# A change to a kernel

A Trainium2 kernel in raw Bass. Each change is traced through the code before it is run; then its result is given, and at the end why.

## The inputs

From the reference program:

~~~python
kernel_name = 'mk_cond_resid_d4_seqx_r8_8ac655'
~~~

The reference program's inputs, by name, type and shape:

~~~text
x: float32 [8, 128, 512]
condB_coeff: float32 [8]
itok_B_0_2: int32 [8]
itok_B_14_62: int32 [8]
itok_B_3_7: int32 [8]
mask_Bx4096x4096_ik1: int32 [8, 512, 512]
L0_cond_W: float32 [512, 512]
L0_cond_b: float32 [512]
L1_cond_W: float32 [512, 512]
L1_cond_lora_A: float32 [5, 512, 32]
L1_cond_lora_B_w: float32 [512, 32]
L2_cond_W: float32 [512, 512]
L2_cond_b: float32 [512]
L2_cond_lora_A: float32 [64, 512, 16]
L2_cond_lora_B: float32 [64, 512, 16]
L3_cond_A: float32 [8, 512, 16]
L3_cond_B: float32 [8, 16, 512]
~~~

## The kernel

This version passes the check below.

~~~python
from contextlib import ExitStack
import concourse.bass as bass
from concourse import mybir
P = 128
F32 = mybir.dt.float32
F32R = mybir.dt.float32r
I32 = mybir.dt.int32
ALU = mybir.AluOpType
ACT = mybir.ActivationFunctionType
def lora_stack_kernel(nc, x, coeff, idx1, idx2, idx3, mask, w0, b0, w1, a1, b1, w2, b2, a2, bm2, a3, bm3, consts, out):
    B, S, D = x.shape
    C = D // P
    NPAIR = B // 2
    R1 = a1.shape[2]
    R2 = a2.shape[2]
    R3 = bm3.shape[1]
    Q = 4
    SCALE1, SCALE2 = 0.5, 2.0
    W2B = 2 * S
    assert S == P and R1 * Q == P and 2 * R2 * Q == P and 2 * R3 * Q == P
    groups = [("x", 0), ("x", 1)] + [("w0", c) for c in range(C)]
    groups += [("w1", 0), ("w1", 1), ("x1", 0), ("w1", 2), ("w1", 3), ("b1", 0), ("x1", 1)]
    FIRST = len(groups)
    for p in range(NPAIR):
        more = p + 1 < NPAIR
        fill1 = [[("x", 2 * p + 2)] * more, [("b2", p)], [("a3", p)], [("b3", p)]]
        fill2 = [[("x1", 2 * p + 2)] * more, [("x", 2 * p + 3)] * more, [], []]
        for o in range(C):
            groups += fill1[o] + [("w2", o)] * (p == 0)
        for o in range(C):
            groups += fill2[o]
        groups += [("x1", 2 * p + 3)] * more
    number = {g: n for n, g in enumerate(groups)}
    slot = [n % (4 if n < FIRST else 2) for n in range(len(groups))]
    last_user = [max([m for m in range(n) if slot[m] == slot[n]], default=None) for n in range(len(groups))]
    split_number = {g: n for n, g in enumerate([g for g in groups if g[0] != "w0"])}
    low_number = {(layer, p): 3 * p + layer - 1 for p in range(NPAIR) for layer in (1, 2, 3)}
    raws = [("w", 0), ("m", 0), ("m", 1), ("w", 1), ("w", 2)] + [("m", b) for b in range(2, B)]
    RAW = 4
    raw_number = {g: n for n, g in enumerate(raws)}
    with ExitStack() as ctx:
        def sb(name, shape, dt=F32):
            return ctx.enter_context(nc.sbuf_tensor(name, shape, dt))
        def ps(name, shape):
            return ctx.enter_context(nc.psum_tensor(name, shape, F32))
        def sem(name):
            return ctx.enter_context(nc.semaphore(name))
        ident = sb("ident", [P, P])[:, :]
        pairmask = sb("pairmask", [P, W2B])[:, :]
        ident_r = sb("ident_r", [P, P], F32R)
        idx_sb = sb("idx_sb", [1, 3 * B], I32)
        coeff_sb = sb("coeff_sb", [P, B])
        coeff2 = sb("coeff2", [P, B])
        ncoeff = sb("ncoeff", [P, B])
        xsum = sb("xsum", [P, B])
        b0_sb = sb("b0_sb", [P, D])
        b2_sb = sb("b2_sb", [P, C])
        junk = sb("junk", [P, D], mybir.dt.bfloat16)
        raw = [sb(f"raw{i}", [P, C, D]) for i in range(RAW)]
        x_in = [sb(f"x_in{i}", [P, 2, D]) for i in range(2)]
        a1_in = sb("a1_in", [P, C, 4, R1])
        a2_in = sb("a2_in", [P, C, 4, R2])
        bm2_in = sb("bm2_in", [P, C, 4, R2])
        a3_in = sb("a3_in", [P, C, 4, R3])
        bm3_in = sb("bm3_in", [2 * R3, 2, D])
        b1_in = sb("b1_in", [P, C, R1])
        turn_b = sb("turn_b", [P, C, Q, 2 * R2])
        turn_a = sb("turn_a", [P, C, Q, 2 * R3])
        w0t = sb("w0t", [P, C, D])
        w1t = [sb(f"w1t_{s}", [P, C, D], F32R) for s in ("hi", "lo")]
        w2t = [sb(f"w2t_{s}", [P, C, D], F32R) for s in ("hi", "lo")]
        e_hi_sb = [sb(f"e_hi{i}", [P, C, D], F32R) for i in range(2)]
        e_sum_sb = [sb(f"e_sum{i}", [P, C, D]) for i in range(2)]
        e_lo_sb = [sb(f"e_lo{i}", [P, C, D], F32R) for i in range(2)]
        xt = [[sb(f"xt{i}_{s}", [P, C, S], F32R) for s in ("hi", "lo")] for i in range(2)]
        x1_sb = [sb(f"x1_{i}", [P, D]) for i in range(2)]
        x1t = [sb(f"x1t_{s}", [P, C, W2B], F32R) for s in ("hi", "lo")]
        x2t = [sb(f"x2t_{s}", [P, C, W2B], F32R) for s in ("hi", "lo")]
        x3t = [sb(f"x3t_{s}", [P, C, W2B], F32R) for s in ("hi", "lo")]
        a1_st = sb("a1_st", [P, C, 2, Q, R1], F32R)
        a2_st = sb("a2_st", [P, C, Q, 2 * R2], F32R)
        b3_st = sb("b3_st", [P, C, Q, 2 * R3], F32R)
        b1_st = sb("b1_st", [P, D], F32R)
        b2_st = sb("b2_st", [P, D], F32R)
        a3_st = sb("a3_st", [P, D], F32R)
        low_sb = sb("low_sb", [P, W2B], F32R)
        out_sb = [sb(f"out_sb{i}", [P, D]) for i in range(2)]
        ps_a = [ps(f"ps_a{i}", [P, D]) for i in range(2)]
        ps_lt = [ps(f"ps_l{i}", [P, C, P]) for i in range(2)]
        ps_t = [ps(f"ps_t{i}", [P, C, P]) for i in range(2)] + ps_lt
        ps_l = [t[:, :, :].rearrange("p c q -> p (c q)")[:, 0:W2B] for t in ps_lt]
        ps_low = ps("ps_low", [P, D])
        ps_o = ps("ps_o", [P, D])
        ident_in = sem("ident_in")
        pairmask_in = sem("pairmask_in")
        coeff_in = sem("coeff_in")
        bias_in = sem("bias_in")
        idx_in = sem("idx_in")
        raw_in = [[sem(f"raw{i}_in{h}") for h in range(2)] for i in range(RAW)]
        x_arrived = [sem(f"x_arrived{i}") for i in range(2)]
        b1_arrived = sem("b1_arrived")
        picked = [sem(f"picked{p}") for p in range(NPAIR)]
        diag_added = [sem(f"diag{k}_added") for k in range(3)]
        ident_ready = sem("ident_ready")
        coeff_ready = sem("coeff_ready")
        staged = sem("staged")
        a1_hi = sem("a1_hi")
        a2_hi = sem("a2_hi")
        a1_done = sem("a1_done")
        a2_done = sem("a2_done")
        xsum_done = sem("xsum_done")
        tr_ready = sem("tr_ready")
        tr_hi = sem("tr_hi")
        tr_done = sem("tr_done")
        e_sum = sem("e_sum")
        e_hi = sem("e_hi")
        e_lo = [sem("e_lo_dve"), sem("e_lo_pool")]
        a_ready = sem("a_ready")
        x1_done = sem("x1_done")
        low_ready = sem("low_ready")
        low_hi = sem("low_hi")
        low_done = sem("low_done")
        l_ready = sem("l_ready")
        l_hi = sem("l_hi")
        l_done = sem("l_done")
        o_ready = sem("o_ready")
        o_done = sem("o_done")
        out_sent = [sem(f"out_sent{i}") for i in range(2)]
        block = ctx.enter_context(nc.Block())
        @block.sync
        def _(sp):
            def load_raw(kind, n):
                i = raw_number[kind, n]
                if i >= RAW:
                    was, m = raws[i - RAW]
                    if was == "m":
                        sp.wait_ge(e_sum, 2 * m + 2)
                    else:
                        sp.wait_ge(tr_ready, number[f"w{m}", C - 1] + 1)
                if kind == "w":
                    src, dst = (w0, w1, w2)[n], raw[i % RAW][:, :, :]
                else:
                    src, dst = mask[n], raw[i % RAW][:, :, :].bitcast(I32)
                for h in range(2):
                    part = slice(2 * h, 2 * h + 2)
                    sp.dma_start(dst[:, part, :], src.rearrange("(c p) n -> p c n", p=P)[:, part, :])\
                      .then_inc(raw_in[i % RAW][h], 16)
            def load_x(p):
                if p >= 2:
                    sp.wait_ge(tr_ready, number["x", 2 * p - 3] + 1)
                    sp.wait_ge(xsum_done, 2 * p - 2)
                sp.dma_start(x_in[p % 2][:, :, :],
                             x[2 * p:2 * p + 2].rearrange("b s d -> s b d")).then_inc(x_arrived[p % 2], 16)
            def pick(p):
                if p >= 2:
                    sp.wait_ge(tr_ready, number["b3", p - 2] + 1)
                    sp.wait_ge(staged, 2 * p - 1)
                    sp.wait_ge(a1_done, 2 * p - 2)
                    sp.wait_ge(a2_done, p - 1)
                for b in (2 * p, 2 * p + 1):
                    def index(k, n):
                        return sp.value_load(idx_sb[0:1, k * B + b:k * B + b + 1], min_val=0, max_val=n - 1)
                    i1 = index(0, a1.shape[0])
                    sp.dma_start(a1_in[:, :, b % 4, :],
                                 a1[bass.ds(i1, 1)].rearrange("l (c p) r -> p (l c) r", p=P)).then_inc(picked[p], 16)
                    i2 = index(1, a2.shape[0])
                    sp.dma_start(a2_in[:, :, b % 4, :],
                                 a2[bass.ds(i2, 1)].rearrange("l (c p) r -> p (l c) r", p=P)).then_inc(picked[p], 16)
                    sp.dma_start(bm2_in[:, :, b % 4, :],
                                 bm2[bass.ds(i2, 1)].rearrange("l (p c) r -> p (l c) r", p=P)).then_inc(picked[p], 16)
                    i3 = index(2, a3.shape[0])
                    sp.dma_start(a3_in[:, :, b % 4, :],
                                 a3[bass.ds(i3, 1)].rearrange("l (p c) r -> p (l c) r", p=P)).then_inc(picked[p], 16)
                    sp.dma_start(bm3_in[R3 * (b % 2):R3 * (b % 2) + R3, p % 2, :],
                                 bm3[bass.ds(i3, 1)].rearrange("l r i -> (l r) i")).then_inc(picked[p], 16)
            sp.dma_start(ident, consts[:, 0:P]).then_inc(ident_in, 16)
            load_x(0)
            load_raw("w", 0)
            load_raw("m", 0)
            for k, src in enumerate((idx1, idx2, idx3)):
                sp.dma_start(idx_sb[0:1, k * B:(k + 1) * B], src.rearrange("(a n) -> a n", a=1)).then_inc(idx_in, 16)
            load_raw("m", 1)
            load_raw("w", 1)
            sp.dma_start(b1_in[:, :, :], b1.rearrange("(p c) r -> p c r", p=P)).then_inc(b1_arrived, 16)
            sp.wait_ge(idx_in, 48)
            pick(0)
            load_raw("w", 2)
            load_x(1)
            load_raw("m", 2)
            pick(1)
            load_raw("m", 3)
            for p in range(NPAIR):
                if p + 2 < NPAIR:
                    load_x(p + 2)
                    load_raw("m", 2 * p + 4)
                    pick(p + 2)
                    load_raw("m", 2 * p + 5)
                for b in (2 * p, 2 * p + 1):
                    sp.wait_ge(o_done, b + 1)
                    sp.dma_start(out[b], out_sb[b % 2][:, :]).then_inc(out_sent[b % 2], 16)
            for i in range(2):
                sp.wait_ge(out_sent[i], 16 * NPAIR)
        @block.gpsimd
        def _(pool):
            def diagonal(k):
                i = raw_number["w", k]
                for c in range(C):
                    if c % 2 == 0:
                        pool.wait_ge(raw_in[i % RAW][c // 2], 16 * (i // RAW + 1))
                    d = raw[i % RAW][:, c, c * P:(c + 1) * P]
                    nc.gpsimd.tensor_tensor(d, d, ident, ALU.add).then_inc(diag_added[k], 1)
            def e_rest(b):
                pool.wait_ge(e_hi, 2 * b + 2)
                part = slice(C // 2, C)
                nc.gpsimd.tensor_tensor(e_lo_sb[b % 2][:, part, :], e_sum_sb[b % 2][:, part, :],
                                        e_hi_sb[b % 2][:, part, :].bitcast(F32), ALU.subtract).then_inc(e_lo[1], 1)
            def a1_rest(p):
                for b in range(2):
                    pool.wait_ge(a1_hi, 2 * p + b + 1)
                    nc.gpsimd.tensor_tensor(a1_st[:, :, b, Q - 1, :], a1_in[:, :, p % 2 * 2 + b, :],
                                            a1_st[:, :, b, 0, :].bitcast(F32), ALU.subtract).then_inc(a1_done, 1)
            def a2_rest(p):
                pool.wait_ge(a2_hi, p + 1)
                src = a2_in[:, :, p % 2 * 2:p % 2 * 2 + 2, :].rearrange("p c b r -> p c (b r)")
                nc.gpsimd.tensor_tensor(a2_st[:, :, Q - 1, :], src, a2_st[:, :, 0, :].bitcast(F32),
                                        ALU.subtract).then_inc(a2_done, 1)
            pool.dma_start(coeff_sb[:, :], coeff.partition_broadcast(P)).then_inc(coeff_in, 16)
            pool.wait_ge(raw_in[raw_number["m", 0]][1], 16)
            pool.dma_start(pairmask, consts[:, P:P + W2B]).then_inc(pairmask_in, 16)
            pool.dma_start(b0_sb[:, :], b0.partition_broadcast(P)).then_inc(bias_in, 16)
            pool.dma_start(b2_sb[:, :], b2.rearrange("(c p) -> p c", p=P),
                           allow_slow_non_contiguous=True).then_inc(bias_in, 16)
            pool.wait_ge(ident_in, 16)
            e_rest(0)
            e_rest(1)
            a1_rest(0)
            diagonal(2)
            a2_rest(0)
            e_rest(2)
            for p in range(NPAIR - 1):
                e_rest(2 * p + 3)
                a1_rest(p + 1)
                if 2 * p + 4 < B:
                    e_rest(2 * p + 4)
                a2_rest(p + 1)
        @block.tensor
        def _(pe):
            def group(g, blocks):
                n = number[g]
                was = last_user[n]
                if was is not None:
                    if groups[was][0] == "w0":
                        pe.wait_ge(tr_hi, was + 1)
                    else:
                        pe.wait_ge(tr_done, split_number[groups[was]] + 1)
                for m, cols, src in blocks:
                    last = pe.transpose(ps_t[slot[n]][0:m, cols[0], 0:cols[1]], src, ident[0:cols[1], 0:cols[1]])
                last.then_inc(tr_ready, 1)
            def x_turn(b):
                pe.wait_ge(x_arrived[b // 2 % 2], 16 * (b // 4 + 1))
                group(("x", b), [(P, (c, P), x_in[b // 2 % 2][:, b % 2, c * P:(c + 1) * P]) for c in range(C)])
            def w_turn(k, c):
                r = raw[raw_number["w", k] % RAW]
                if c == 0:
                    for h in range(2):
                        pe.wait_ge(raw_in[raw_number["w", k] % RAW][h], 16 * (raw_number["w", k] // RAW + 1))
                pe.wait_ge(diag_added[k], c + 1)
                group((f"w{k}", c), [(P, (o, P), r[:, o, c * P:(c + 1) * P]) for o in range(C)])
            def x1_turn(b):
                pe.wait_ge(x1_done, b + 1)
                group(("x1", b), [(P, (c, P), x1_sb[b % 2][:, c * P:(c + 1) * P]) for c in range(C)])
            def columns_turn(name, p, src):
                pe.wait_ge(staged, {"b1": 1, "b2": 2 * p + 2, "a3": 2 * p + 3}[name])
                group((name, p), [(P, (c, P), src[:, c, :, :]) for c in range(C)])
            def b3_turn(p):
                pe.wait_ge(picked[p], 16 * 10)
                group(("b3", p), [(P, (c, 2 * R3), bm3_in[:, p % 2, c * P:(c + 1) * P]) for c in range(C)])
            def natural(b, fill=None):
                pe.wait_ge(tr_done, split_number["x", b] + 1)
                if b >= 2:
                    pe.wait_ge(x1_done, b - 1)
                if b % 2 == 0 and b >= 4:
                    pe.wait_ge(o_done, b - 2)
                xh, xl = xt[b % 2]
                eh, el = e_hi_sb[b % 2], e_lo_sb[b % 2]
                for c in range(C):
                    if c % 2 == 0:
                        pe.wait_ge(e_hi, 2 * b + c // 2 + 1)
                    pe.matmul(ps_a[b % 2][:, :], xh[:, c, :], eh[:, c, :], start=(c == 0), stop=False)
                    pe.matmul(ps_a[b % 2][:, :], xl[:, c, :], eh[:, c, :], start=False, stop=False)
                if fill:
                    fill()
                for c in range(C):
                    if c % 2 == 0:
                        pe.wait_ge(e_lo[c // 2], b + 1)
                    last = pe.matmul(ps_a[b % 2][:, :], xh[:, c, :], el[:, c, :], start=False, stop=(c == C - 1))
                last.then_inc(a_ready, 1)
            def low(layer, p, src, stack):
                n = low_number[layer, p]
                if n:
                    pe.wait_ge(low_done, n)
                if layer == 1:
                    for b in range(2):
                        if b == 1:
                            pe.wait_ge(tr_done, split_number["x1", 2 * p + 1] + 1)
                        for c in range(C):
                            for s in range(2):
                                last = pe.matmul(ps_low[:, b * S:(b + 1) * S], stack[:, c, b, :, :],
                                                 src[s][:, c, b * S:b * S + S],
                                                 start=(c == 0 and s == 0), stop=(c == C - 1 and s == 1))
                else:
                    for c in range(C):
                        pe.wait_ge(l_done, 8 * p + 4 * (layer - 2) + c + 1)
                        for s in range(2):
                            last = pe.matmul(ps_low[:, 0:W2B], stack[:, c, :, :], src[s][:, c, :],
                                             start=(c == 0 and s == 0), stop=(c == C - 1 and s == 1))
                last.then_inc(low_ready, 1)
            def turned(layer, p, src, w, second, fill):
                f = 2 * p + layer - 1
                for o in range(C):
                    if 4 * f + o >= 2:
                        pe.wait_ge(l_done, 4 * f + o - 1)
                    cols = slice(o * P, (o + 1) * P)
                    for c in range(C):
                        pe.matmul(ps_l[o % 2], w[0][:, c, cols], src[0][:, c, :], start=(c == 0), stop=False)
                        pe.matmul(ps_l[o % 2], w[0][:, c, cols], src[1][:, c, :], start=False, stop=False)
                        pe.matmul(ps_l[o % 2], w[1][:, c, cols], src[0][:, c, :], start=False, stop=False)
                    if o == 0:
                        pe.wait_ge(low_done, low_number[layer, p] + 1)
                    pe.matmul(ps_l[o % 2], second[:, cols], low_sb[:, :], start=False, stop=True)\
                        .then_inc(l_ready, 1)
                    fill(o)
            def layer1(p):
                def fill(o):
                    if o == 0 and p + 1 < NPAIR:
                        x_turn(2 * p + 2)
                    if o == 1:
                        columns_turn("b2", p, turn_b)
                    if o == 2:
                        columns_turn("a3", p, turn_a)
                    if o == 3:
                        b3_turn(p)
                    if p == 0:
                        w_turn(2, o)
                pe.wait_ge(tr_done, split_number["x1", 2 * p] + 1)
                pe.wait_ge(a1_done, 2 * p + 2)
                low(1, p, x1t, a1_st)
                turned(1, p, x1t, w1t, b1_st, fill)
            def layer2(p):
                def fill(o):
                    if o == 0 and p + 1 < NPAIR:
                        x1_turn(2 * p + 2)
                    if o == 1 and p + 1 < NPAIR:
                        x_turn(2 * p + 3)
                pe.wait_ge(tr_done, split_number["b3", p] + 1)
                if p == 0:
                    pe.wait_ge(tr_done, split_number["w2", C - 1] + 1)
                pe.wait_ge(a2_done, p + 1)
                low(2, p, x2t, a2_st)
                turned(2, p, x2t, w2t, b2_st, fill)
            def layer3(p):
                low(3, p, x3t, b3_st)
                banks = (ps_o, ps_a[0])
                if p:
                    pe.wait_ge(o_done, 2 * p)
                pe.wait_ge(x1_done, min(2 * p + 3, B))
                for b in range(2):
                    for c in range(C):
                        for s in range(2):
                            pe.matmul(banks[b][:, c * P:(c + 1) * P], x3t[s][:, c, b * S:(b + 1) * S], ident_r[:, :],
                                      start=(c == 0 and s == 0), stop=False, skip_group_check=True)
                if p + 1 < NPAIR:
                    x1_turn(2 * p + 3)
                pe.wait_ge(low_done, low_number[3, p] + 1)
                for b in range(2):
                    pe.matmul(banks[b][:, :], low_sb[:, b * S:(b + 1) * S], a3_st[:, :], start=False, stop=True,
                              skip_group_check=True).then_inc(o_ready, 1)
            pe.wait_ge(ident_in, 16)
            x_turn(0)
            x_turn(1)
            for c in range(C):
                w_turn(0, c)
            natural(0)
            def fill():
                w_turn(1, 0)
                w_turn(1, 1)
                x1_turn(0)
                w_turn(1, 2)
            natural(1, fill)
            w_turn(1, 3)
            columns_turn("b1", 0, turn_b)
            x1_turn(1)
            pe.wait_ge(ident_ready, 1)
            for p in range(NPAIR):
                layer1(p)
                if p + 1 < NPAIR:
                    natural(2 * p + 2)
                layer2(p)
                if p + 1 < NPAIR:
                    natural(2 * p + 3)
                layer3(p)
        @block.scalar
        def _(act):
            def round_group(g, dst, view=None, scale=1.0):
                act.wait_ge(tr_ready, number[g] + 1)
                src = ps_t[slot[number[g]]][:, :, :] if view is None else view(ps_t[slot[number[g]]])
                act.activation(dst, src, ACT.Copy, scale=scale).then_inc(tr_hi, 1)
            def x_sum(b):
                act.wait_ge(x_arrived[b // 2 % 2], 16 * (b // 4 + 1))
                act.wait_ge(coeff_ready, 2)
                if b:
                    act.wait_ge(xsum_done, b)
                act.activation(junk[:, :], x_in[b // 2 % 2][:, b % 2, :], ACT.Copy, scale=ncoeff[:, b:b + 1],
                               accum_out=xsum[:, b:b + 1]).then_inc(xsum_done, 1)
            def x_round(b):
                if b >= 2:
                    act.wait_ge(a_ready, b - 1)
                round_group(("x", b), xt[b % 2][0][:, :, :])
            def e_round(b, h):
                act.wait_ge(e_sum, 2 * b + h + 1)
                if b >= 2:
                    act.wait_ge(a_ready, b - 1)
                part = slice(2 * h, 2 * h + 2)
                act.activation(e_hi_sb[b % 2][:, part, :], e_sum_sb[b % 2][:, part, :], ACT.Copy).then_inc(e_hi, 1)
            def x1_round(b):
                round_group(("x1", b), x1t[0][:, :, (b % 2) * S:(b % 2 + 1) * S])
            def natural_order(t):
                return t[:, :, :].rearrange("k c q -> k q c")
            def b2_round(p):
                round_group(("b2", p), b2_st[:, :].rearrange("k (q c) -> k q c", c=C), natural_order, SCALE2)
            def a3_round(p):
                round_group(("a3", p), a3_st[:, :].rearrange("k (q c) -> k q c", c=C), natural_order)
            def b3_round(p):
                round_group(("b3", p), b3_st[:, :, 0:Q - 1, :],
                            lambda t: t[:, :, 0:2 * R3].unsqueeze(2).broadcast_to([P, C, Q - 1, 2 * R3]))
            def block_round(layer, p, o):
                act.wait_ge(l_ready, 8 * p + 4 * (layer - 1) + o + 1)
                if layer == 1:
                    act.activation(x2t[0][:, o, :], ps_l[o % 2], ACT.Copy).then_inc(l_hi, 1)
                else:
                    act.activation(x3t[0][:, o, :], ps_l[o % 2], ACT.Identity, bias=b2_sb[:, o:o + 1])\
                       .then_inc(l_hi, 1)
            def outs(p):
                for b in range(2):
                    act.wait_ge(o_ready, 2 * p + b + 1)
                    if p:
                        act.wait_ge(out_sent[b], 16 * p)
                    act.activation(out_sb[b][:, :], (ps_o, ps_a[0])[b][:, :], ACT.Copy).then_inc(o_done, 1)
            def stage(dst, src, last_group):
                if last_group:
                    act.wait_ge(tr_ready, number[last_group] + 1)
                act.activation(dst[:, :, :, :], src.unsqueeze(2).broadcast_to([P, C, Q, 2 * R2]), ACT.Copy)\
                   .then_inc(staged, 1)
            def pair_of(t, p):
                return t[:, :, p % 2 * 2:p % 2 * 2 + 2, :].rearrange("p c b r -> p c (b r)")
            def adapters_stage(p):
                act.wait_ge(picked[p], 16 * 10)
                stage(turn_b, pair_of(bm2_in, p), ("b2", p - 1) if p else ("b1", 0))
                stage(turn_a, pair_of(a3_in, p), ("a3", p - 1) if p else None)
            def a1_stack(p):
                act.wait_ge(picked[p], 16 * 10)
                if p:
                    act.wait_ge(low_ready, low_number[1, p - 1] + 1)
                for b in range(2):
                    act.activation(a1_st[:, :, b, 0:Q - 1, :],
                                   a1_in[:, :, p % 2 * 2 + b, :].unsqueeze(2).broadcast_to([P, C, Q - 1, R1]),
                                   ACT.Copy).then_inc(a1_hi, 1)
            def a2_stack(p):
                act.wait_ge(picked[p], 16 * 10)
                if p:
                    act.wait_ge(low_ready, low_number[2, p - 1] + 1)
                act.activation(a2_st[:, :, 0:Q - 1, :],
                               pair_of(a2_in, p).unsqueeze(2).broadcast_to([P, C, Q - 1, 2 * R2]),
                               ACT.Copy).then_inc(a2_hi, 1)
            act.wait_ge(ident_in, 16)
            act.activation(ident_r[:, :], ident, ACT.Copy).then_inc(ident_ready, 1)
            def w_round(k, w, c):
                round_group((f"w{k}", c), w[:, c, :].rearrange("p (o q) -> p o q", o=C))
            x_round(0)
            x_round(1)
            for c in range(C):
                w_round(0, w0t, c)
            for b in range(2):
                for h in range(2):
                    e_round(b, h)
                x_sum(b)
            act.wait_ge(b1_arrived, 16)
            stage(turn_b, b1_in[:, :, :], None)
            w_round(1, w1t[0], 0)
            w_round(1, w1t[0], 1)
            x1_round(0)
            w_round(1, w1t[0], 2)
            a1_stack(0)
            w_round(1, w1t[0], 3)
            round_group(("b1", 0), b1_st[:, :].rearrange("k (q c) -> k q c", c=C), natural_order, SCALE1)
            x1_round(1)
            adapters_stage(0)
            a2_stack(0)
            act.wait_ge(bias_in, 32)
            for p in range(NPAIR):
                more = p + 1 < NPAIR
                block_round(1, p, 0)
                if more:
                    x_round(2 * p + 2)
                if p == 0:
                    w_round(2, w2t[0], 0)
                block_round(1, p, 1)
                b2_round(p)
                if p == 0:
                    w_round(2, w2t[0], 1)
                    e_round(2, 0)
                elif more:
                    e_round(2 * p + 3, 0)
                block_round(1, p, 2)
                a3_round(p)
                if p == 0:
                    w_round(2, w2t[0], 2)
                    e_round(2, 1)
                block_round(1, p, 3)
                b3_round(p)
                if p == 0:
                    w_round(2, w2t[0], 3)
                elif more:
                    e_round(2 * p + 3, 1)
                if more:
                    x_sum(2 * p + 2)
                if p == 0:
                    e_round(3, 0)
                if more:
                    adapters_stage(p + 1)
                    a1_stack(p + 1)
                block_round(2, p, 0)
                if more:
                    x1_round(2 * p + 2)
                if p == 0:
                    e_round(3, 1)
                block_round(2, p, 1)
                if more:
                    x_round(2 * p + 3)
                if 0 < p and 2 * p + 4 < B:
                    e_round(2 * p + 4, 0)
                block_round(2, p, 2)
                block_round(2, p, 3)
                if p == 0:
                    e_round(4, 0)
                elif 2 * p + 4 < B:
                    e_round(2 * p + 4, 1)
                if more:
                    x_sum(2 * p + 3)
                    a2_stack(p + 1)
                    x1_round(2 * p + 3)
                outs(p)
                if p == 0:
                    e_round(4, 1)
        @block.vector
        def _(dve):
            def rest_group(g, dst, hi, view=None, scale=1.0):
                dve.wait_ge(tr_hi, number[g] + 1)
                src = ps_t[slot[number[g]]][:, :, :] if view is None else view(ps_t[slot[number[g]]])
                if scale == 1.0:
                    op = dve.tensor_tensor(dst, src, hi.bitcast(F32), ALU.subtract)
                else:
                    op = dve.scalar_tensor_tensor(dst, src, scale, hi.bitcast(F32), ALU.mult, ALU.subtract)
                op.then_inc(tr_done, 1)
            def x_rest(b):
                rest_group(("x", b), xt[b % 2][1][:, :, :], xt[b % 2][0][:, :, :])
            def e_build(b, h):
                i = raw_number["m", b]
                dve.wait_ge(raw_in[i % RAW][h], 16 * (i // RAW + 1))
                part = slice(2 * h, 2 * h + 2)
                if b >= 2:
                    dve.wait_ge(e_lo[h], b - 1)
                dve.scalar_tensor_tensor(e_sum_sb[b % 2][:, part, :], raw[i % RAW][:, part, :].bitcast(I32),
                                         coeff2[:, b:b + 1], w0t[:, part, :], ALU.mult, ALU.add).then_inc(e_sum, 1)
            def e_rest(b):
                dve.wait_ge(e_hi, 2 * b + 1)
                part = slice(0, C // 2)
                dve.tensor_tensor(e_lo_sb[b % 2][:, part, :], e_sum_sb[b % 2][:, part, :],
                                  e_hi_sb[b % 2][:, part, :].bitcast(F32), ALU.subtract).then_inc(e_lo[0], 1)
            def x1_take(b):
                dve.wait_ge(a_ready, b + 1)
                dve.wait_ge(xsum_done, b + 1)
                if b >= 2:
                    dve.wait_ge(tr_ready, number["x1", b - 2] + 1)
                dve.scalar_tensor_tensor(x1_sb[b % 2][:, :], ps_a[b % 2][:, :], xsum[:, b:b + 1], b0_sb[:, :],
                                         ALU.add, ALU.add).then_inc(x1_done, 1)
            def x1_rest(b):
                cols = slice((b % 2) * S, (b % 2 + 1) * S)
                rest_group(("x1", b), x1t[1][:, :, cols], x1t[0][:, :, cols])
            def natural_order(rows):
                return lambda t: t[rows, :, :].rearrange("k c q -> k q c")
            def third_rows(t, g, scale):
                rows = slice(2 * R1, 3 * R1)
                part = t[rows, :].rearrange("k (q c) -> k q c", c=C)
                rest_group(g, part, part, natural_order(rows), scale)
            def b3_rest(p):
                rest_group(("b3", p), b3_st[:, :, Q - 1, :], b3_st[:, :, 0, :], lambda t: t[:, :, 0:2 * R3])
            def low_take(layer, p):
                n = low_number[layer, p]
                dve.wait_ge(low_ready, n + 1)
                rows = slice(R1, 2 * R1)
                if layer == 1:
                    dve.tensor_copy(low_sb[:, :], ps_low[:, 0:W2B]).then_inc(low_hi, 1)
                    dve.wait_ge(low_hi, n + 1)
                    dve.tensor_tensor(low_sb[rows, :], ps_low[rows, 0:W2B], low_sb[rows, :].bitcast(F32),
                                      ALU.subtract).then_inc(low_done, 1)
                    return
                if n == 1:
                    dve.wait_ge(pairmask_in, 16)
                dve.tensor_tensor(low_sb[:, :], ps_low[:, 0:W2B], pairmask, ALU.mult).then_inc(low_hi, 1)
                dve.wait_ge(low_hi, n + 1)
                for b in range(2):
                    cols = slice(b * S, (b + 1) * S)
                    last = dve.scalar_tensor_tensor(low_sb[rows, cols], ps_low[rows, cols],
                                                    pairmask[rows, b * S:b * S + 1], low_sb[rows, cols].bitcast(F32),
                                                    ALU.mult, ALU.subtract)
                last.then_inc(low_done, 1)
            def block_rest(layer, p, o):
                dve.wait_ge(l_hi, 8 * p + 4 * (layer - 1) + o + 1)
                if layer == 1:
                    dve.tensor_tensor(x2t[1][:, o, :], ps_l[o % 2], x2t[0][:, o, :].bitcast(F32),
                                      ALU.subtract).then_inc(l_done, 1)
                else:
                    dve.scalar_tensor_tensor(x3t[1][:, o, :], ps_l[o % 2], b2_sb[:, o:o + 1],
                                             x3t[0][:, o, :].bitcast(F32), ALU.add, ALU.subtract).then_inc(l_done, 1)
            def w_rest(k, w, c):
                rest_group((f"w{k}", c), w[1][:, c, :].rearrange("p (o q) -> p o q", o=C),
                           w[0][:, c, :].rearrange("p (o q) -> p o q", o=C))
            def diagonal(k):
                i = raw_number["w", k]
                for c in range(C):
                    if c % 2 == 0:
                        dve.wait_ge(raw_in[i % RAW][c // 2], 16 * (i // RAW + 1))
                    d = raw[i % RAW][:, c, c * P:(c + 1) * P]
                    dve.tensor_tensor(d, d, ident, ALU.add).then_inc(diag_added[k], 1)
            dve.wait_ge(coeff_in, 16)
            dve.tensor_scalar(ncoeff[:, :], coeff_sb[:, :], -1.0, None, ALU.mult).then_inc(coeff_ready, 1)
            dve.tensor_scalar(coeff2[:, :], coeff_sb[:, :], 2.0, None, ALU.mult).then_inc(coeff_ready, 1)
            dve.wait_ge(coeff_ready, 2)
            dve.wait_ge(ident_in, 16)
            x_rest(0)
            diagonal(0)
            x_rest(1)
            for b in range(2):
                for h in range(2):
                    if b == 0:
                        dve.wait_ge(tr_hi, number["w0", 2 * h + 1] + 1)
                    e_build(b, h)
                e_rest(b)
            diagonal(1)
            dve.wait_ge(bias_in, 32)
            x1_take(0)
            w_rest(1, w1t, 0)
            w_rest(1, w1t, 1)
            x1_rest(0)
            x1_take(1)
            w_rest(1, w1t, 2)
            w_rest(1, w1t, 3)
            third_rows(b1_st, ("b1", 0), SCALE1)
            x1_rest(1)
            for p in range(NPAIR):
                more = p + 1 < NPAIR
                low_take(1, p)
                block_rest(1, p, 0)
                if more:
                    x_rest(2 * p + 2)
                if p == 0:
                    w_rest(2, w2t, 0)
                    e_build(2, 0)
                elif more:
                    e_build(2 * p + 3, 0)
                block_rest(1, p, 1)
                third_rows(b2_st, ("b2", p), SCALE2)
                if p == 0:
                    w_rest(2, w2t, 1)
                    e_build(2, 1)
                block_rest(1, p, 2)
                third_rows(a3_st, ("a3", p), 1.0)
                if p == 0:
                    w_rest(2, w2t, 2)
                    e_rest(2)
                elif more:
                    e_build(2 * p + 3, 1)
                block_rest(1, p, 3)
                b3_rest(p)
                if p == 0:
                    w_rest(2, w2t, 3)
                    e_build(3, 0)
                elif more:
                    e_rest(2 * p + 3)
                if more:
                    x1_take(2 * p + 2)
                low_take(2, p)
                if p == 0:
                    e_build(3, 1)
                block_rest(2, p, 0)
                if more:
                    x1_rest(2 * p + 2)
                if 0 < p and 2 * p + 4 < B:
                    e_build(2 * p + 4, 0)
                block_rest(2, p, 1)
                if more:
                    x_rest(2 * p + 3)
                if p == 0:
                    e_rest(3)
                block_rest(2, p, 2)
                if 0 < p and 2 * p + 4 < B:
                    e_build(2 * p + 4, 1)
                block_rest(2, p, 3)
                if p == 0:
                    e_build(4, 0)
                elif 2 * p + 4 < B:
                    e_rest(2 * p + 4)
                if more:
                    x1_take(2 * p + 3)
                low_take(3, p)
                if more:
                    x1_rest(2 * p + 3)
                if p == 0:
                    e_build(4, 1)
                    e_rest(4)
_INS = ["x", "condB_coeff", "itok_B_0_2", "itok_B_14_62", "itok_B_3_7", "mask_Bx4096x4096_ik1",
        "L0_cond_W", "L0_cond_b", "L1_cond_W", "L1_cond_lora_A", "L1_cond_lora_B_w",
        "L2_cond_W", "L2_cond_b", "L2_cond_lora_A", "L2_cond_lora_B", "L3_cond_A", "L3_cond_B"]
def kernel(**inputs):
    import numpy as _np
    import concourse.bacc as _bacc
    from concourse import mybir as _mybir
    from concourse.bass_utils import run_bass_kernel_spmd as _run
    nc = _bacc.Bacc("TRN2", target_bir_lowering=False, num_devices=1)
    arrays, args = {}, []
    for name in _INS:
        a = _np.ascontiguousarray(inputs[name])
        arrays[f"in_{name}_dram"] = a
        args.append(nc.dram_tensor(f"in_{name}_dram", a.shape, _mybir.dt.from_np(a.dtype), kind="ExternalInput").ap())
    rows, half = _np.arange(128) // 16 % 2, _np.arange(256) // 128
    consts = _np.concatenate([_np.eye(128, dtype=_np.float32),
                              (rows[:, None] == half[None, :]).astype(_np.float32)], axis=1)
    arrays["consts_dram"] = _np.ascontiguousarray(consts)
    args.append(nc.dram_tensor("consts_dram", consts.shape, _mybir.dt.float32, kind="ExternalInput").ap())
    args.append(nc.dram_tensor("out_dram", (8, 128, 512), _mybir.dt.float32, kind="ExternalOutput").ap())
    lora_stack_kernel(nc, *args)
    r = _run(nc, [arrays], core_ids=[0])
    return r.results[0]["out_dram"]
~~~

## The check

Each version is built for the chip and then run in the instruction-level simulator with its race detector on. The run must end, and the outputs must be finite and agree with the reference within bounds. A version can fail by a data race, a semaphore race, a deadlock, NaN or inf, wrong values, a read of memory that it has not written, or a refusal by the build. The simulator fills memory that was never written with NaN and refuses most reads of bytes that still belong to an earlier tile.

## Change 1, to the kernel above

~~~diff
--- before.py
+++ after.py
@@ -47,7 +47,6 @@
             return ctx.enter_context(nc.semaphore(name))
         ident = sb("ident", [P, P])[:, :]
         pairmask = sb("pairmask", [P, W2B])[:, :]
-        ident_r = sb("ident_r", [P, P], F32R)
         idx_sb = sb("idx_sb", [1, 3 * B], I32)
         coeff_sb = sb("coeff_sb", [P, B])
         coeff2 = sb("coeff2", [P, B])
@@ -76,6 +75,7 @@
         x1_sb = [sb(f"x1_{i}", [P, D]) for i in range(2)]
         x1t = [sb(f"x1t_{s}", [P, C, W2B], F32R) for s in ("hi", "lo")]
         x2t = [sb(f"x2t_{s}", [P, C, W2B], F32R) for s in ("hi", "lo")]
+        x3t_whole = sb("x3t_whole", [P, C, W2B])
         x3t = [sb(f"x3t_{s}", [P, C, W2B], F32R) for s in ("hi", "lo")]
         a1_st = sb("a1_st", [P, C, 2, Q, R1], F32R)
         a2_st = sb("a2_st", [P, C, Q, 2 * R2], F32R)
@@ -101,7 +101,7 @@
         b1_arrived = sem("b1_arrived")
         picked = [sem(f"picked{p}") for p in range(NPAIR)]
         diag_added = [sem(f"diag{k}_added") for k in range(3)]
-        ident_ready = sem("ident_ready")
+        x3_kept = sem("x3_kept")
         coeff_ready = sem("coeff_ready")
         staged = sem("staged")
         a1_hi = sem("a1_hi")
@@ -320,6 +320,10 @@
                 for o in range(C):
                     if 4 * f + o >= 2:
                         pe.wait_ge(l_done, 4 * f + o - 1)
+                    if layer == 2 and o >= 2:
+                        pe.wait_ge(x3_kept, C * p + o - 1)
+                    if layer == 1 and p and o < 2:
+                        pe.wait_ge(x3_kept, C * p + o - 2)
                     cols = slice(o * P, (o + 1) * P)
                     for c in range(C):
                         pe.matmul(ps_l[o % 2], w[0][:, c, cols], src[0][:, c, :], start=(c == 0), stop=False)
@@ -366,9 +370,10 @@
                 pe.wait_ge(x1_done, min(2 * p + 3, B))
                 for b in range(2):
                     for c in range(C):
-                        for s in range(2):
-                            pe.matmul(banks[b][:, c * P:(c + 1) * P], x3t[s][:, c, b * S:(b + 1) * S], ident_r[:, :],
-                                      start=(c == 0 and s == 0), stop=False, skip_group_check=True)
+                        if b == 0:
+                            pe.wait_ge(x3_kept, C * p + c + 1)
+                        pe.matmul(banks[b][:, c * P:(c + 1) * P], x3t_whole[:, c, b * S:(b + 1) * S], ident,
+                                  is_transpose=True, start=(c == 0), stop=False, skip_group_check=True)
                 if p + 1 < NPAIR:
                     x1_turn(2 * p + 3)
                 pe.wait_ge(low_done, low_number[3, p] + 1)
@@ -390,7 +395,6 @@
             w_turn(1, 3)
             columns_turn("b1", 0, turn_b)
             x1_turn(1)
-            pe.wait_ge(ident_ready, 1)
             for p in range(NPAIR):
                 layer1(p)
                 if p + 1 < NPAIR:
@@ -440,6 +444,10 @@
                 else:
                     act.activation(x3t[0][:, o, :], ps_l[o % 2], ACT.Identity, bias=b2_sb[:, o:o + 1])\
                        .then_inc(l_hi, 1)
+                    if p and o == 0:
+                        act.wait_ge(o_ready, 2 * p)
+                    act.activation(x3t_whole[:, o, :], ps_l[o % 2], ACT.Identity, bias=b2_sb[:, o:o + 1])\
+                       .then_inc(x3_kept, 1)
             def outs(p):
                 for b in range(2):
                     act.wait_ge(o_ready, 2 * p + b + 1)
@@ -472,8 +480,6 @@
                 act.activation(a2_st[:, :, 0:Q - 1, :],
                                pair_of(a2_in, p).unsqueeze(2).broadcast_to([P, C, Q - 1, 2 * R2]),
                                ACT.Copy).then_inc(a2_hi, 1)
-            act.wait_ge(ident_in, 16)
-            act.activation(ident_r[:, :], ident, ACT.Copy).then_inc(ident_ready, 1)
             def w_round(k, w, c):
                 round_group((f"w{k}", c), w[:, c, :].rearrange("p (o q) -> p o q", o=C))
             x_round(0)
@@ -541,12 +547,13 @@
                     e_round(2 * p + 4, 0)
                 block_round(2, p, 2)
                 block_round(2, p, 3)
+                if more:
+                    x_sum(2 * p + 3)
                 if p == 0:
                     e_round(4, 0)
                 elif 2 * p + 4 < B:
                     e_round(2 * p + 4, 1)
                 if more:
-                    x_sum(2 * p + 3)
                     a2_stack(p + 1)
                     x1_round(2 * p + 3)
                 outs(p)
@@ -661,6 +668,8 @@
             for p in range(NPAIR):
                 more = p + 1 < NPAIR
                 low_take(1, p)
+                if p == 1:
+                    e_rest(4)
                 block_rest(1, p, 0)
                 if more:
                     x_rest(2 * p + 2)
@@ -718,7 +727,6 @@
                     x1_rest(2 * p + 3)
                 if p == 0:
                     e_build(4, 1)
-                    e_rest(4)
 _INS = ["x", "condB_coeff", "itok_B_0_2", "itok_B_14_62", "itok_B_3_7", "mask_Bx4096x4096_ik1",
         "L0_cond_W", "L0_cond_b", "L1_cond_W", "L1_cond_lora_A", "L1_cond_lora_B_w",
         "L2_cond_W", "L2_cond_b", "L2_cond_lora_A", "L2_cond_lora_B", "L3_cond_A", "L3_cond_B"]
~~~

### Trace

1. Hunks in order.
- `ident_r` (512 B per partition) goes.
- `x3t_whole` [P, C, W2B] fp32 (4096 B per partition) is added.
- Semaphore `ident_ready` becomes `x3_kept`.
- `turned` gains two `x3_kept` waits, guarding the `ps_l` banks.
- `layer3` replaces 16 float32r matmuls by 8 `is_transpose=True` matmuls of `x3t_whole` against `ident`, into `ps_o` and `ps_a[0]`.
- The PE's `ident_ready` wait goes, as do the ACT's ident copy and its `ident_in` wait.
- `block_round` layer 2 gains a second activation into `x3t_whole`.
- `x_sum(2p+3)` moves before `e_round(4,0)` or `e_round(2p+4,1)`.
- DVE `e_rest(4)` moves from the end of p=0 to p=1, after `low_take(1,1)`.

2. Space. D=512, C=4, R1=32, R2=R3=16, B=8, in bytes per partition.
- ident, pairmask, idx, coeff group, b0, b2 and junk: 512+1024+96+128+2048+16+1024 = 4848.
- raw 32768 and x_in 8192 give 45808.
- a1_in 2048, a2_in, bm2_in and a3_in 3072, bm3_in 4096, b1_in 512 and the turn buffers 4096 give 59632.
- w0t, w1t and w2t 40960 and the e buffers 49152 give 149744.
- xt 8192, x1_sb 4096, x1t, x2t and x3t 24576 and whole 4096 give 190704.
- a1_st 4096, a2_st and b3_st 4096, b1_st, b2_st and a3_st 6144, low_sb 1024 and out_sb 4096 give 210160.

The Trainium skill's SBUF page gives about 208 KiB usable on trn2. The new total is about 2,700 bytes under that, and rounding the few small tensors upward costs far less.

3. Who writes `x3t_whole` before the transposes read it? ACT writes block o as `act.activation(x3t_whole[:, o, :], ps_l[o % 2], ACT.Identity, bias=b2_sb[:, o:o + 1])` with `.then_inc(x3_kept, 1)`. In `layer3` the PE waits `x3_kept, C * p + c + 1` when b == 0. At p=0 the waits are 1, 2, 3, 4; at p=3 they are 13 to 16. ACT makes 4 increments per pair, so each value means exactly block c of pair p. The b=1 pass follows on the same queue. The increment is on the activation itself, so it fires at completion. `b2_sb` is covered by `act.wait_ge(bias_in, 32)` ahead of the loop.

4. Can ACT overwrite `x3t_whole` while the previous pair's transposes read it? At p=1, o=0, ACT waits `o_ready, 2`. Those two increments are on the last matmuls of layer3(0), issued after its transposes, and matmuls complete in program order. Blocks o=1 to 3 follow on ACT. At p=3 the value is 6, again the full count of the preceding pairs. The edge holds.

5. Reuse of `ps_l`. Within layer 2, block o=2 takes bank 0 again and waits `x3_kept, 4p+1`, meaning block 0 is kept; o=3 waits 4p+2, meaning block 1. Both are right. The next layer 1 with p=1, o=0 waits `C * p + o - 2` = 2, but the last reader of bank 0 was block o=2 of pair 0, whose count is 3. Is the wait one short? By itself it is. However layer3(0) stands earlier on the PE and already waited `x3_kept` 4, at c=3. So both banks have been released before layer1(1) issues. At p=3 layer3(2) waited 12, while the loose wait asks 10. The short constant has no effect.

6. Layer 2's blocks 0 and 1 overwrite banks holding layer 1's blocks 2 and 3. Those have only the old hi and lo readers, and `l_done` at 4f+o-1 covers them.

7. ACT's second read of `ps_l[o % 2]` against the DVE. The first activation increments `l_hi`; `block_rest` then waits `l_hi` and reads the same bank. The new activation also reads that bank, and no wait stands between these two. There is no write in the pair: each reads `ps_l` and writes a different SBUF buffer. As memory ordering it is no conflict. The Trainium skill's PSUM page, though, says that a ScalarE read and a VectorE read of one bank and quadrant at once raise the collision error on the chip. This is a real hardware hazard. Whether the simulator's detector counts two reads as a bank conflict is not shown by the printed lines. It stays open as the largest risk.

8. Operands of the transposes. Stationary `x3t_whole[:, c, 128 cols]` is fp32 [128,128], `ident` is fp32 [128,128], and the output is 128 fp32 columns of one bank. The result is x3 in token-by-feature order, 512 columns after four blocks. The mode passes the value itself, so hi plus lo is no longer needed: whole equals `ps_l` plus b2.

9. Written bits. c=0 has `start=True`, clearing the bank's bits; c=1 to 3 with `start=False` find clear bits, overwrite and set theirs. The final `low_sb` matmul with `start=False` must then add over all 512 columns. The PSUM page says 1- and 2-byte transposes always clear the bank and a narrow one may set no bit, but that an fp32 transpose did set its bits. This one is fp32, so the addition works. `x1_turn(2p+3)` in between writes slots 0 or 1 of `ps_t`, in other banks.

10. Bank ownership in `layer3` still rests on `o_done, 2 * p` for both output banks and `x1_done, min(2p+3, B)` for `ps_a[0]`; both waits precede the loop. The narrower readers of x3t hi and lo remain in `low(3, ...)`, with its `l_done` waits.

11. The removed ident wait on ACT. No remaining ACT instruction reads `ident`; its first work waits `tr_ready`. The PE keeps its own `pe.wait_ge(ident_in, 16)`. `ident_r` and `ident_ready` have no printed use left.

12. `x_sum(2p+3)` earlier on ACT. It waits `x_arrived`, already met by `x_round(2p+2)` for that pair, and `xsum_done`. The order among the x_sums is the same, so counts and `load_x` waits keep their meaning.

13. `e_rest(4)` later. It waits `e_hi, 9`, supplied by `e_round(4,0)` at ACT p=0. `low_take(1,1)` before it needs only layer1(1)'s `low`, which precedes natural(4), the first waiter on `e_lo[0]` 5. `e_build(6,0)` wants `e_lo[0]` 5 and comes later on the DVE in p=1, as does `e_rest(5)`. WAR on `e_lo_sb[0]` holds because `e_round(4,0)` waited `a_ready, 3`. No cycle appears.

14. Added waits and cycles. ACT's `o_ready, 2p` at layer 2 comes after `outs(p-1)`, which already waited that value. PE's `x3_kept` waits need only ACT blocks whose `l_ready` was issued earlier.

15. Weighing. Values, space, counts and progress hold. The riskiest write is the reuse of `ps_l` after the kept read, closed by the layer3 wait `C * p + c + 1`. The only open point is the unordered pair of reads in step 7, a bank conflict if the checker counts reads against reads. A pass is forecast, with B as the main alternative.

Verdict before the run: it passes the check (chance of passing: 69 in 100).

### Result

The version failed with a data race.

~~~text
PsumBankConflict: PSUM bank conflict (core 0): DVE READ(ps_l0) and the earlier Activation READ(ps_l0) both use PSUM bank 2, partitions 0-31, and nothing orders them: the earlier instruction is Activation instruction #47 and engine DVE is only synchronized with Activation instructions through #46.
Prior Instruction I-1753 : ACT Activation out=[dt.float32@x3t_whole_set:[[1024, 128], [1, 256]]] in=[dt.float32@ps_l0_set:[[512, 128], [1, 256]], dt.float32@b2_sb_set:[[4, 128], [1, 1]], 1, 0] func=ActivationFunctionType.Identity  update:S[x3_kept]++1
Current Instruction I-2078 : DVE TensorScalarPtr wait:S[l_hi]>=5 out=[dt.float32r@x3t_lo_set:[[1024, 128], [1, 256]]] in=[dt.float32@ps_l0_set:[[512, 128], [1, 256]], dt.float32@b2_sb_set:[[4, 128], [1, 1]], dt.float32@x3t_hi_set:[[1024, 128], [1, 256]]] op0=AluOpType.add reverse0=False op1=AluOpType.subtract reverse1=False apply_transpose=False is_tensor_scalar_addr=False is_scalar_tensor_tensor=True is_tensor_tensor_scan=False negate_second_output=False  update:S[l_done]++1
~~~

## Trying a fix

Step 7 found this fault. Activation #47 is block 0's kept read of `ps_l0`; the DVE's `l_hi` >= 5 reaches only #46. One wait on `x3_kept` in `block_rest` orders the two reads for every layer-2 block, in both banks.

~~~diff
--- before.py
+++ after.py
@@ -629,4 +629,5 @@
                                       ALU.subtract).then_inc(l_done, 1)
                 else:
+                    dve.wait_ge(x3_kept, C * p + o + 1)
                     dve.scalar_tensor_tensor(x3t[1][:, o, :], ps_l[o % 2], b2_sb[:, o:o + 1],
                                              x3t[0][:, o, :].bitcast(F32), ALU.add, ALU.subtract).then_inc(l_done, 1)
~~~

The count `C * p + o + 1` is exactly the kept activation of block o, so the DVE reads the bank only after both ACT reads. ACT's `o_ready` wait before block 0 was already met by `outs(p - 1)`, so no cycle arises, and space is unchanged. What remains untested includes the fp32 transpose with `start=False` followed by an accumulating matmul, and the moved `e_rest(4)`. Both trace clean, so a pass is favoured. Chance of passing: 85 in 100.

The patched version passed the check.

The pass confirms that the added `x3_kept` wait removes the conflict and that the check finds no second fault behind it; it was not run on a chip. The patch cures the fault with no more order than needed. The overlap that it takes away, of the DVE's subtract with ACT's kept read, was the fault itself. Issuing the kept activation ahead of the one that increments `l_hi` would be another place to mend (not run). No run tested the moved `e_rest(4)` or `x_sum(2p+3)` alone.

## Why change 1 failed

The rule comes from the PSUM page: ScalarE and VectorE may not use one PSUM bank and quadrant at once, two reads included. In the passing kernel ACT read the bank once per block, and `l_hi` put the DVE's read after it.

A chip would be harmed if the reads overlap, which releasing the DVE just as ACT's second read becomes ready makes likely (not run). The page measured `PSUM_COLLISION` with wrong data for this pairing.

The trace in hindsight. Step 7 found the exact pair, called it the largest risk and left it open: "As memory ordering it is no conflict", then "Whether the simulator's detector counts two reads as a bank conflict is not shown by the printed lines." It had already cited the page on reads against reads, so the pair needed an order whatever memory ordering says. The missing order does not depend on the schedule, so step 15 should have let it decide the forecast instead of leaving it as "The only open point" beside a pass.

Step 15 also says that the reuse of `ps_l` after the kept read is closed by the layer3 wait. That wait covers only the reuse by the next pair; within layer 2 the new `x3_kept` wait in `turned` covers it, as step 5 says. The reuse is ordered either way. The space total of 210160 bytes in step 2 recounts correctly, and step 5 holds: the layer3 wait at c=3 covers the loose constant. The pass of the patched version does not test that constant: there the DVE waits for the kept read before it increments `l_done`, so the `l_done` wait in `turned` already covers the reuse.

To carry over. When a change adds a second read of a PSUM bank on ScalarE after the increment that releases VectorE onto that bank, look for an order between the added read and VectorE's access. On trn2 a ScalarE read and a VectorE read of one bank and quadrant that nothing orders are already a conflict.
